# A change to a kernel

A Trainium2 kernel in raw Bass. Each change is traced through the code before it is run; then its result is given, and at the end why.

## The inputs

From the reference program:

~~~python
kernel_name = 'mk_metaformer_d1_conv_nchw256_r2_3d605d'
~~~

The reference program's inputs, by name, type and shape:

~~~text
x: float32 [16, 128, 32, 32]
L0_conv_m1_Win: float32 [2048, 1024]
L0_conv_m1_convw: float32 [1024, 1, 4]
L0_conv_m1_convb: float32 [1024]
L0_conv_m1_Wx: float32 [68, 1024]
L0_conv_m1_Wdt: float32 [1024, 64]
L0_conv_m1_bdt: float32 [1024]
L0_conv_m1_Alog: float32 [1024, 2]
L0_conv_m1_D: float32 [1024]
L0_conv_m1_Wout: float32 [1024, 1024]
L0_conv_m2_Win: float32 [2048, 1024]
L0_conv_m2_convw: float32 [1024, 1, 4]
L0_conv_m2_convb: float32 [1024]
L0_conv_m2_Wx: float32 [68, 1024]
L0_conv_m2_Wdt: float32 [1024, 64]
L0_conv_m2_bdt: float32 [1024]
L0_conv_m2_Alog: float32 [1024, 2]
L0_conv_m2_D: float32 [1024]
L0_conv_m2_Wout: float32 [1024, 1024]
L0_conv_ln1_g: float32 [1024]
L0_conv_ln1_b: float32 [1024]
L0_conv_ln2_g: float32 [1024]
L0_conv_ln2_b: float32 [1024]
L0_conv_W_mid: float32 [128, 128]
L0_conv_W_spa: float32 [1024, 1024]
L0_conv_b_spa: float32 [1024]
L0_conv_W_res: float32 [128, 128]
L0_ffn_W_gat: float32 [128, 16]
L0_ffn_att_src: float32 [4, 4]
L0_ffn_att_dst: float32 [4, 4]
L0_ffn_b_gat: float32 [16]
L0_ffn_ln_gamma: float32 [16]
L0_ffn_ln_beta: float32 [16]
L0_ffn_W1: float32 [4, 128, 256]
L0_ffn_b1: float32 [4, 256]
L0_ffn_W2: float32 [4, 256, 128]
L0_ffn_b2: float32 [4, 128]
L0_ffn_edge_index: int32 [2, 524288]
~~~

## The kernel

This version passes the check below. Parts that the changes do not touch are left out, as marked.

~~~python
from contextlib import ExitStack
import concourse.bass as bass
from concourse import mybir
ALU = mybir.AluOpType
ACT = mybir.ActivationFunctionType
AX = mybir.AxisListType
F32 = mybir.dt.float32
BF16 = mybir.dt.bfloat16
I32 = mybir.dt.int32
P = 128
LOG_P = 7
B, C, S = 16, 128, 1024
# ... lines 13 to 16 left out
QW = 512
# ... lines 18 to 22 left out
BINS = M // P
HEADS, EXP = 4, 4
# ... lines 25 to 38 left out
FR = 64
LOG_FR = 6
LOG_2FR = 7
FD = 48
LOG_GROUP = 5
THIRD = 21846
WIDE = 2 * FR
# ... lines 46 to 48 left out
SUMS = HEADS * (EXP + 1)
OUTS = SUMS + HEADS
class Chain:
    def __init__(self, eng, sem, base=0):
        self.eng, self.sem, self.base, self.n = eng, sem, base, 0
# ... lines 54 to 66 left out
    def end(self, per):
        assert self.n == per, (self.n, per)
def sort_plan():
    plan = []
    for k in range(1, LOG_E + 1):
        if k >= LOG_F:
            plan.append((FLIP, LOG_F - 1, k - LOG_F))
        if k > LOG_F:
            plan.append((TURN, LOG_F - 1, 0))
            plan += [(UP, LOG_F - 1, b) for b in range(k - LOG_F - 1, -1, -1)]
            plan += [(UP, LOG_F - 1 if b < LOG_F - 1 else b - 1, b) for b in range(LOG_F - 1, LOG_P - 1, -1)]
            plan.append((TURN, LOG_F - 1, 0))
        for b in range((LOG_P if k > LOG_F else k) - 1, -1, -1):
            plan.append((BOTH, k, b) if k < LOG_F else (UP, LOG_F - 1 if b < LOG_F - 1 else b - 1, b))
    return plan
def sides(keys, s, b, half):
    r = 1 << b
    if s > b:
        at = keys.rearrange("p (n s m b r) -> p n s m b r", s=2, m=1 << (s - b - 1), b=2, r=r)
        return [at[:, :, half, :, x, :] for x in range(2)]
    at = keys.rearrange("p (b s r) -> p b s r", b=2, s=2)
    return [at[:, x, half, :] for x in range(2)]
# ... lines 89 to 92 left out
UNITS = 6
HEAD = 8
# ... lines 95 to 98 left out
STEPS = TOK_AT + B + 2
PRE_TICKS = (2,) * 4 + (4, 5) * 6
EARLY_TICKS = (4,) * 15
TICKS = 3
PACKETS = 7
# ... lines 104 to 109 stand in the diff
NO_NODE = 1 << 30
PADS = -(-FIRST_LAST // P)
NQ_ALL = B * S // QW
SLOTS = 7
AHEAD = 8
# ... lines 115 to 120 left out
def sort_places(plan):
    stages, groups = {}, {}
    tick, turn, last = 0, 0, None
    places = [(b - B, q) for b in range(B) for q in range(PRE_TICKS[b])]
    firsts = []
    for t in range(STEPS):
        firsts.append(len(places))
        places += [(t, q) for q in range(EARLY_TICKS[t] if t < len(EARLY_TICKS) else TICKS)]
    for n, (kind, _, _) in enumerate(plan):
        if kind == TURN:
            t, q = last
            first = PACKETS * (t + 1) + TURN_LAG[min(q, TICKS - 1)]
            for g in range(KF // QW):
                groups[divmod(first + g, PACKETS)] = (turn, g)
            turn += 1
            tick = firsts[t + 2] + (1 if q >= TICKS - 1 else 0)
        elif kind == FLIP:
            stages.setdefault(last, []).append(n)
        else:
            last = places[tick]
# ... lines 141 to 143 left out
def unit_chunks(t, y):
    s, d = divmod(t - OUT_AT, KC)
    at = UNITS * d + UNITS // 3 * y
    return [4 * KC * s + u for u in range(at, at + UNITS // 3) if u < 4 * KC and 0 <= s < NI]
def program(nc, a, stop=99):
# ... lines 149 to 151 left out
    def sem(name):
        return ctx.enter_context(nc.semaphore(name))
# ... lines 154 to 156 left out
    with ctx:
        stage = ctx.enter_context(ExitStack())
        def sb(name, shape, dt, where=None):
            return (where or ctx).enter_context(nc.sbuf_tensor(name, shape, dt))
        def ps(name, shape, dt, where=None):
            return (where or ctx).enter_context(nc.psum_tensor(name, shape, dt))
        sorted_d, first_d, len_d, sums_d, r_d, sz_d, xt_d, v_d, tab_d = (
            scr[k] for k in ("sorted", "first", "len", "sums", "r", "sz", "xt", "v", "tab"))
        s_passed = sem("s_passed")
        def wait_apart(eng, *waits):
            for sem_, n in waits:
                eng.wait_ge(sem_, n)
            eng.sem_inc(s_passed, 1)
# ... lines 170 to 178 stand in the diff
        key_at = sb("key_at", [P, 1], I32)
        b_at = sb("b_at", [P, 1], I32)
        big = sb("big", [P, 3 * KC * QW], F32)
        tok_t = sb("tokens", [P, B, S], F32)
        tokens = tok_t[:].rearrange("p b n -> p (b n)")
# ... lines 184 to 187 left out
        edge_k = big[:, 6 * FR:7 * FR].bitcast(I32)
        back = big[:, 7 * FR:8 * FR]
        one_f = big[:, 8 * FR:8 * FR + WIDE]
        at = 8 * FR + WIDE
        n_start, lo_cap, bin_f, n_edge, next_lo = (big[:, at + n:at + n + 1] for n in range(5))
# ... lines 193 to 199 stand in the diff
            drop = work[:, 5 * WIDE + 1:6 * WIDE + 2]
            n_drop = merge_k[0]
            edge_f = work[:, 6 * WIDE + 2:6 * WIDE + 2 + FR]
            node_i = work[:, 3 * WIDE:3 * WIDE + FR].bitcast(I32)
            loop_k = work[:, 3 * WIDE + FR:4 * WIDE].bitcast(I32)
            node_x = work[:, 0:FR + 1].bitcast(I32)
            edge_i = work[:, WIDE:WIDE + FR].bitcast(I32)
            v.tensor_copy(lo_at[:, y], next_lo)
            v.memset(half_k[:, WIDE:WIDE + 1], 0)
# ... lines 209 to 213 left out
            for to, op in ((merge_k[0][:, 0:FR], ALU.min), (merge_k[0][:, FR:WIDE], ALU.max)):
                last = v.scalar_tensor_tensor(out=to, in0=edge_k.bitcast(F32), scalar=cap,
# ... lines 216 to 223 left out
            merged = kept[:, 0].bitcast(I32)
            odd, next_one = (merge_k[n][:].bitcast(I32) for n in range(2))
            ck(v.tensor_scalar(half_k[:, 0:WIDE], merged, KEY_LAST, None, ALU.logical_shift_right))
            v.tensor_scalar(odd, half_k[:, 0:WIDE], 1, None, ALU.bitwise_and)
            ck(v.scalar_tensor_tensor(out=next_one, in0=half_k[:, 0:WIDE], scalar=1.0, in1=half_k[:, 1:WIDE + 1],
                                      op0=ALU.add, op1=ALU.is_equal))
            ck(v.tensor_tensor(drop[:, 1:WIDE + 1], next_one, odd, ALU.is_gt))
            yield
            ck(v.tensor_tensor_scan(n_drop[:], one_f, drop[:, 0:WIDE], 0.0, ALU.mult, ALU.add))
# ... lines 233 to 235 left out
            for b in range(LOG_FR):
                d = 1 << b
                ck(v.tensor_scalar(hop_k, kept_i[:, 1], b, 1, ALU.logical_shift_right, ALU.bitwise_and), wait_apart)
                ck(v.copy_predicated(kept[:, :, 0:WIDE - d], hop_k[:, d:WIDE].unsqueeze(1)
                                     .to_broadcast([P, 2, WIDE - d]), kept[:, :, d:WIDE]))
                yield
            merged = kept_i[:, 0, 0:FR]
            v.tensor_scalar(src_at[:, y], merged, M - 1, None, ALU.bitwise_and)
            v.tensor_scalar(node_x[:, 0:1], next_lo, float((KEY_BIAS >> KEY_DST) - 1), None, ALU.add)
            v.tensor_scalar(node_x[:, 1:FR + 1], merged, KEY_DST, None, ALU.logical_shift_right)
            ck(v.tensor_scalar(edge_i, merged, LOG_M, 1, ALU.logical_shift_right, ALU.bitwise_and))
            yield
            if width < FR:
                v.memset(starts[:, y, width:FR], 0.0)
            v.tensor_tensor(starts[:, y, 0:width], node_x[:, 1:width + 1], node_x[:, 0:width], ALU.subtract)
            ck(v.tensor_copy(edge_f[:], edge_i))
            v.tensor_scalar(dummy[:, y], edge_f[:], BIG, -BIG, ALU.mult, ALU.add)
            v.tensor_reduce(n_start, starts[:, y, 0:width], AX.X, ALU.add)
            ck(v.tensor_reduce(n_edge, edge_f[:, 0:width], AX.X, ALU.add))
            v.tensor_copy(n_start_i[:, y], n_start)
            v.tensor_tensor(next_lo, next_lo, n_start, ALU.add)
            ck(v.tensor_tensor(row_pos[:], row_pos[:], n_edge, ALU.add))
            ck(v.tensor_copy(key_at[:], row_pos[:]))
            v.sem_inc(s_idx, 1)
            yield
        s_key = sem("s_key")
        s_idx = sem("s_idx")
        s_const = sem("s_const")
        x_in = a["x"].rearrange("b c h w -> b c (h w)")
        plan = sort_plan()
        stages, groups = sort_places(plan)
        turns = [n for n, step in enumerate(plan) if step[0] == TURN]
        done_at = [0]
        for kind, _, _ in plan:
            done_at.append(done_at[-1] + {UP: 4, BOTH: 4, FLIP: 2, TURN: 0}[kind])
        def keys_in(n):
            return sum(1 for kind, _, _ in plan[:n] if kind != FLIP) % 2
        def half_done(n, half):
            kind, s, _ = plan[n - 1]
            return done_at[n - 1] + (done_at[n] - done_at[n - 1]) // 2 * (half + 1) if s == LOG_F - 1 else done_at[n]
        with ExitStack() as st, nc.Block() as block:
            w = [{k: a[f"m{m}_{k}"] for k in ("WinT", "convw", "convb", "WxT", "WdtT", "bdt", "Alog", "D", "WoutT")}
# ... lines 278 to 409 left out
            def dt_use(j, b=None):
                s, jj = divmod(j, KC)
                per = KC + 1 + 2 * NST
                return per * s + (1 if jj == 0 else 1 + 2 * NST + jj) if b is None else per * s + (2 + b if b >= 0 else 0)
# ... lines 414 to 426 left out
            first_hop = big[:, big_at:big_at + WIDE].bitcast(I32)
# ... lines 428 to 444 left out
            def _(sp):
                def load_in(n):
                    if n < 2 * NJ:
# ... lines 448 to 451 left out
                        at = (j % KC) * P + z * S
                        sp.dma_start(w_in[:, n % WIN], w[layer(j // KC)]["WinT"].rearrange("(k p) n -> p k n", p=P)
                                     [:, :, at:at + P]).then_inc(s_win[n % WIN], 16)
# ... lines 455 to 461 left out
                def load_dt(j):
                    if 0 <= j < NJ:
                        if j >= 2:
                            sp.wait_ge(s_dtm, dt_use(j - 2) + 1)
                        at = (j % KC) * P
                        sp.dma_start(w_dt[:, j % 2], w[layer(j // KC)]["WdtT"][:, at:at + P]).then_inc(s_wdt[j % 2], 16)
                def load_x(m):
                    sp.dma_start(w_x[:], w[m]["WxT"].rearrange("(k p) n -> p k n", p=P)).then_inc(s_wx, 16)
                def load_ln(m):
                    for to, name in ((ln_g, "g"), (ln_b, "b")):
                        sp.dma_start(to, a[f"ln{m + 1}_{name}"].rearrange("(o n) -> o n", o=1).partition_broadcast(P)
# ... lines 473 to 533 left out
                for t in range(STEPS):
# ... lines 535 to 564 left out
                    if n is not None and n < B:
# ... lines 566 to 625 left out
            def _(g):
# ... lines 627 to 639 left out
                for x in range(3):
                    if x == 2:
                        g.wait_ge(s_rowi, 2)
                    g.indirect_dma_start(row_of[x].bitcast(I32), None,
                                         sorted_d[0:NE, :].rearrange("(r c) o -> r (c o)", c=KF),
                                         bass.IndirectOffsetOnAxis(ap=row_i[:, x:x + 1], axis=0)).then_inc(s_rows, 16)
# ... lines 646 to 661 left out
                for b in range(B):
                    if b == DIRECT:
                        g.wait_ge(s_oc, 4 * KC * (NI - 1))
                        g.wait_ge(s_at, 1)
                        g.indirect_dma_start(edge_k, None, sorted_d[:, :],
                                             bass.IndirectOffsetOnAxis(ap=key_at[:, 0:1], axis=0)).then_inc(s_key, 16)
# ... lines 668 to 688 left out
            def _(t_):
# ... lines 690 to 852 left out
            def _(s_):
# ... lines 854 to 1040 left out
            def _(v):
# ... lines 1042 to 1065 left out
                def sort_stage(n):
                    kind, s, b = plan[n]
                    x = keys_in(n)
                    for half in range(2):
                        if n and plan[n - 1][0] == TURN:
                            v.wait_ge(s_tev, turns.index(n - 1) * GB + GB // 2 * (half + 1))
                        elif n and plan[n - 1][1] == s:
                            v.wait_ge(s_cmp, done_at[n - 1] + (done_at[n] - done_at[n - 1]) // 2 * (half + 1))
                        elif not half:
# ... lines 1075 to 1141 left out
                def norm_second(n):
# ... lines 1143 to 1146 left out
                    v.tensor_scalar(sn, out_ps[:, 2 * (n % 2):2 * (n % 2) + 2].rearrange("p h n -> p (h n)"),
                                    mv[:, n % 2, 0:1], rstd[:, 0:1], ALU.subtract, ALU.mult).then_inc(s_ls, 1)
# ... lines 1149 to 1194 left out
                for n in range(8):
                    op = v.tensor_scalar(bit_i[:, n:n + 1], gray_i[:], n, 1, ALU.logical_shift_right, ALU.bitwise_and)
                ck(op)
                v.tensor_scalar(sign[:], bit_i[:], -2.0, 1.0, ALU.mult, ALU.add)
                ck(v.tensor_scalar(bin_key[:, 0:1], part_i[:], LOG_P + KEY_DST, None, ALU.logical_shift_left))
                v.tensor_scalar(gray_i[:], part_i[:], 1.0, None, ALU.add)
                ck(v.tensor_scalar(bin_key[:, 0:1], bin_key[:, 0:1], KEY_BIAS, None, ALU.bitwise_or))
                for n, x in ((1, part_i), (2, gray_i)):
                    v.tensor_scalar(bin_key[:, n:n + 1], x[:], LOG_P + KEY_LAST, LAST_KEY, ALU.logical_shift_left,
                                    ALU.bitwise_or)
                ck(v.tensor_scalar(bin_key[:, 3:4], gray_i[:], LOG_P + KEY_DST, KEY_BIAS, ALU.logical_shift_left,
# ... lines 1206 to 1209 left out
                first = keys[0][:]
                high = keys[1][:].bitcast(I32)
                v.wait_ge(s_edges, 32)
                ck(v.tensor_scalar(first, src_i, 0.0, float(M), ALU.is_lt, ALU.mult))
                v.tensor_scalar(high, dst_i, LOG_M, None, ALU.logical_shift_right)
                ck(v.tensor_tensor(first, src_i, first, ALU.add))
                v.tensor_scalar(dst_i, dst_i, M - 1, None, ALU.bitwise_and)
                ck(v.tensor_scalar(high, high, 1.0, None, ALU.min))
                ck(v.scalar_tensor_tensor(out=dst_i, in0=high, scalar=float(M), in1=dst_i, op0=ALU.mult, op1=ALU.max))
                v.scalar_tensor_tensor(out=high, in0=first, scalar=float(M - 1), in1=high, op0=ALU.is_ge, op1=ALU.max)
                ck(v.tensor_scalar(src_i, first, float(M - 1), 0.0, ALU.min, ALU.max))
                ck(v.tensor_scalar(first.bitcast(I32), dst_i, KEY_DST, KEY_BIAS | KEY_EDGE, ALU.logical_shift_left,
                                   ALU.bitwise_or))
                ck(v.tensor_tensor(first.bitcast(I32), first.bitcast(I32), src_i, ALU.bitwise_or))
                ck(v.tensor_scalar(dst_i, dst_i, KEY_LAST, LAST_KEY, ALU.logical_shift_left, ALU.bitwise_or))
                v.copy_predicated(first, high, dst_i.bitcast(F32)).then_inc(s_keys, 1)
# ... lines 1226 to 1234 left out
                first_merge = merge(v, Chain(v, s_early), 0, FR, first_work, first_hop)
                for t in range(STEPS):
                    if t == FIRST_MERGE:
                        v.wait_ge(s_key, 16)
# ... lines 1239 to 1268 left out
                    if t == SEARCH + 2:
                        v.wait_ge(s_rows, 32)
                        rows_before(0)
                        v.sem_inc(s_rowi, 1)
                        rows_before(1)
                    if t == SEARCH + 3:
                        v.wait_ge(s_rows, 48)
                        rows_before(2)
                        ck(v.scalar_tensor_tensor(out=ends_f[:], in0=row_f[:], scalar=float(KF), in1=n_in[:],
                                                  op0=ALU.mult, op1=ALU.add))
# ... lines 1279 to 1284 stand in the diff
                        v.wait_ge(s_lend, 48)
                        ends = len_row.rearrange("x o p -> x (o p)")
                        ck(v.tensor_tensor(len_f, ends[:, 2 * P:3 * P], ends[:, P:2 * P], ALU.subtract))
                        ck(v.tensor_reduce(b_over[:], len_f, AX.X, ALU.max))
                        ck(v.tensor_scalar(b_over[:], b_over[:], float(FR - 1 - FIRST_LAST), float(FR), ALU.add, ALU.max))
                        ck(v.tensor_copy(lists_i[:], b_over[:]))
                        ck(v.tensor_scalar(lists_i[:], lists_i[:], LOG_FR, None, ALU.logical_shift_right))
                        v.sem_inc(s_rnd, 1)
# ... lines 1293 to 1305 left out
        s_gc = sem("s_gc")
        s_last = sem("s_last")
        s_more = sem("s_more")
        s_list = sem("s_list")
        s_got = [sem("s_got0"), sem("s_got1")]
        s_mch = sem("s_mch")
# ... lines 1312 to 1317 stand in the diff
        s_packed = sem("s_packed")
        s_block = sem("s_block")
        s_app = sem("s_app")
        s_free = sem("s_free")
        s_turned = sem("s_turned")
# ... lines 1323 to 1337 left out
        at = 3 * EXP * QW
        found = tokens[:, at:at + BINS * OUTS].rearrange("p (n x) -> p n x", x=OUTS)
        at += BINS * OUTS
        rows_n = tokens[:, at:at + BINS * ROW].rearrange("p (n x) -> p n x", x=ROW)
        spare_ring = tokens[:, at:at + EXP * QW]
        at += BINS * ROW
        more_at = at
        more = tokens[:, at:at + BINS * SUMS].rearrange("p (n h e) -> p n h e", h=HEADS, e=EXP + 1)
        at += BINS * SUMS
        two = tokens[:, at:at + 2 * BINS * HEADS].rearrange("p (x n h) -> p x n h", x=2, h=HEADS)
        at += 2 * BINS * HEADS
        base = tokens[:, at:at + BINS * HEADS].rearrange("p (n h) -> p n h", h=HEADS)
        with ExitStack() as st, nc.Block() as block:
            F1 = FR + 1
            work = sb("work", [P, BINS // 8 * FR], F32, st)
            same = work[:].rearrange("p (n f) -> p n f", f=FR)
# ... lines 1354 to 1360 left out
            sum_cap = sb("sum_cap", [P, 1], F32, st)
            out_at = sb("out_at", [P, 2, 1], I32, st)
            b_first = sb("b_first", [P, FIRST_LAST + 1], I32, st)
# ... lines 1364 to 1373 left out
            hold0 = sb("hold0", [P, HEADS, F1], F32, st)
            hold1 = sb("hold1", [P, HEADS, F1], F32, st)
            a_dst = sb("a_dst", [P, HEADS, F1], F32, st)
            sink = sb("sink", [P, HEADS, F1], F32, st)
            logit = sb("logit", [P, HEADS, F1], F32, st)
            peak = sb("peak", [P, HEADS, F1], F32, st)
# ... lines 1380 to 1382 left out
            keep_ps = ps("keep_ps", [P, 3 * QW], F32, st)
            keep = keep_ps[:, 0:SUMS * F1].rearrange("p (h e f) -> p h e f", h=HEADS, e=EXP + 1)
            add = sb("add", [P, HEADS, EXP + 1, F1], F32, st)
            run = sb("run", [P, OUTS, F1], F32, st)
            dist_f = sb("dist_f", [P, FR], F32, st)
            dist = sb("dist", [P, FR], I32, st)
            hop_ps = ps("hop_ps", [P, QW], I32, st)
# ... lines 1390 to 1395 stand in the diff
            big_at += 2 * FR * OUTS
            w1 = big[:, big_at:big_at + EXP * D2].rearrange("p (e f) -> p e f", e=EXP)
            big_at += EXP * D2
            w2 = big[:, big_at:big_at + EXP * FH * P].rearrange("p (e f d) -> p e f d", e=EXP, f=FH)
            big_at += EXP * FH * P
# ... lines 1401 to 1410 left out
            hop_k = hop_ps[:, 0:WIDE]
            of_edge = [b_mark.bitcast(F32), keep_ps[:, SUMS * F1:SUMS * F1 + WIDE]]
            of_edge = [x.rearrange("p (h f) -> p h f", f=FR) for x in of_edge]
            list_w = run[:].rearrange("p x f -> p (x f)")[:, 0:FIRST_LAST].bitcast(I32)
            list_f = keep_ps[:, 0:FIRST_LAST + 1]
            list_i = list_f.bitcast(I32)
            def rounds(eng):
                return eng.value_load(rounds_i[0:1, 0:1], min_val=1, max_val=(NE + P + 2 * FD) // (2 * FD))
# ... lines 1419 to 1421 left out
            def _(sp):
# ... lines 1423 to 1449 left out
                for used in first_sems:
                    sp.sem_clear(used)
            @block.tensor
            def _(t):
# ... lines 1454 to 1464 left out
                for n in range(NQ_ALL * EXP):
# ... lines 1466 to 1469 left out
                    t.matmul(y_ps[:, n % 2], ident[0:1, 0:1].to_broadcast([1, P]),
                             b2[:, e, :].unsqueeze(1).to_broadcast([1, QW // P, P]), start=True, stop=False)
# ... lines 1472 to 1479 left out
            def _(g):
                g.iota(sum_cap[:], pattern=[[0, 1]], base=TR - FR, channel_multiplier=TR,
                       allow_small_or_imprecise_dtypes=True).then_inc(s_gc, 1)
                def load_keys():
                    g.indirect_dma_start(edge_k, None, sorted_d[:, :],
                                         bass.IndirectOffsetOnAxis(ap=key_at[:, 0:1], axis=0)).then_inc(s_key, 16)
                def load_first_last():
                    g.indirect_dma_start(b_first[:, 0:FIRST_LAST], None, sorted_d[:, :],
                                         bass.IndirectOffsetOnAxis(ap=b_at[:, 0:1], axis=0)).then_inc(s_last, 16)
# ... lines 1489 to 1494 stand in the diff
                                             bass.IndirectOffsetOnAxis(ap=src_at[:, y, t:t + 1], axis=0))\
                            .then_inc(s_got[y], 16)
                def append(y):
                    g.indirect_dma_start(sums_d[:, :], bass.IndirectOffsetOnAxis(ap=out_at[:, y, 0:1], axis=0),
                                         sums[:, y].rearrange("p f x -> p (f x)"), None).then_inc(s_app, 16)
                def prepare():
                    load_first_last()
                    g.iota(b_node[:], pattern=[[1, BINS]], base=0, channel_multiplier=BINS)
                    g.iota(list_w, pattern=[[1 << LOG_LIST, FIRST_LAST]], base=1 << LOG_LIST, channel_multiplier=0)
                    g.iota(place_f[:], pattern=[[1, BINS]], base=0, channel_multiplier=0,
                           allow_small_or_imprecise_dtypes=True).then_inc(s_gc, 1)
                def more_lists():
                    with g.Fori(0, lists(g)):
# ... lines 1508 to 1530 stand in the diff
                    pair(False)
                g.wait_ge(s_block, 1)
                append(1)
                wait_apart(g, (s_app, 32 * n + 32 * PAIRS + 16))
# ... lines 1535 to 1544 stand in the diff
                    for n in range(0, BINS, part):
                        mark = b_mark[:, n:n + part].bitcast(F32).unsqueeze(2).to_broadcast([P, part, FR])
                        ck(v.tensor_tensor(same[:], key, mark, ALU.is_equal))
                        ck(v.tensor_reduce(n_same[:, n:n + part], same[:], AX.X, ALU.add))
                    ck(v.tensor_tensor(n_last[:], n_last[:], n_same[:], ALU.add))
                def count_first(ck):
                    n_all = FIRST_LAST
                    node, bit, node_f, far_f, here, gone = (work[:, n * BINS:(n + 1) * BINS] for n in range(6))
                    word = [work[:, n * BINS:(n + 1) * BINS].bitcast(I32) for n in (6, 7)]
                    bit, far = bit.bitcast(I32), node.bitcast(I32)
                    gone = gone.bitcast(I32)
                    v.tensor_scalar(list_at[:], bin_f, float(LAST_KEY >> KEY_LAST), None, ALU.add)
                    v.memset(gone, NO_NODE)
                    ck(v.tensor_scalar(b_first[:, 0:n_all], b_first[:, 0:n_all], KEY_LAST, None, ALU.logical_shift_right))
                    v.memset(b_first[:, n_all:n_all + 1], BINS)
                    v.memset(list_f[:, 0:1], 0.0)
                    ck(v.tensor_scalar(b_first[:, 0:n_all], b_first[:, 0:n_all], list_at[:, 0:1], float(BINS), ALU.subtract,
                                       ALU.min))
                    ck(v.tensor_tensor(list_f[:, 1:n_all + 1], b_first[:, 1:n_all + 1], b_first[:, 0:n_all], ALU.is_equal))
                    v.tensor_scalar(b_first[:, 0:n_all], b_first[:, 0:n_all], NODE_AT, None, ALU.logical_shift_left)
                    ck(v.tensor_tensor_scan(list_f[:, 0:n_all], one_f[:, 0:1].to_broadcast([P, n_all]), list_f[:, 0:n_all], 0.0,
# ... lines 1566 to 1569 left out
                    v.tensor_scalar(n_nodes[:], n_nodes[:], -1.0, float(n_all), ALU.mult, ALU.add)
                    ck(v.tensor_tensor(list_w, list_w, b_first[:, 0:n_all], ALU.bitwise_or))
                    for b in range(LOG_LIST):
                        d = 1 << b
                        if d < n_all:
                            ck(v.tensor_scalar(list_i[:, 0:n_all], list_w, b, 1, ALU.logical_shift_right, ALU.bitwise_and))
                            ck(v.copy_predicated(list_w[:, 0:n_all - d], list_i[:, d:n_all], list_w[:, d:n_all]), wait_apart)
                    v.tensor_scalar(here, place_f[:], n_nodes[:, 0:1], None, ALU.is_lt)
                    ck(v.tensor_scalar(far, list_w[:, 0:BINS], NODE_AT, None, ALU.logical_shift_right))
                    ck(v.tensor_tensor(far_f, far, place_f[:], ALU.subtract))
                    ck(v.tensor_tensor(far, far_f, here, ALU.mult))
                    v.tensor_scalar(bit, here, -1.0, 1.0, ALU.mult, ALU.add)
                    ck(v.tensor_scalar(word[0], list_w[:, 0:BINS], NO_NODE - (1 << LOG_LIST), None, ALU.bitwise_and))
                    ck(v.tensor_tensor(word[0], word[0], far, ALU.bitwise_or))
                    ck(v.copy_predicated(word[0], bit, gone), wait_apart)
                    for n, b in enumerate(range(LOG_P - 1, -1, -1)):
# ... lines 1586 to 1588 left out
                        ck(v.tensor_scalar(bit, old, b, 1, ALU.logical_shift_right, ALU.bitwise_and))
                        ck(v.copy_predicated(new, bit, gone), wait_apart)
                        ck(v.copy_predicated(new[:, d:BINS], bit[:, 0:BINS - d], old[:, 0:BINS - d]), wait_apart)
                    last = word[LOG_P % 2]
                    v.tensor_scalar(far, last, NODE_AT, None, ALU.logical_shift_right)
                    ck(v.tensor_scalar(bit, last, LOG_LIST, (1 << LOG_LIST) - 1, ALU.logical_shift_right, ALU.bitwise_and))
                    ck(v.tensor_tensor(here, far, place_f[:], ALU.is_equal))
                    ck(v.tensor_tensor(node_f, here, bit, ALU.mult))
                    ck(v.tensor_tensor_scan(far_f, node_f, node_f, 0.0, ALU.max, ALU.max))
                    v.tensor_copy(n_last[:, 0:1], far_f[:, 0:1])
                    ck(v.tensor_tensor(n_last[:, 1:BINS], far_f[:, 1:BINS], far_f[:, 0:BINS - 1], ALU.subtract))
                def count_more():
                    with v.Fori(0, lists(v)) as i:
                        ck = Chain(v, s_list)
                        ck(v.tensor_scalar(b_pos[:], b_pos[:], float(FR), float(NE), ALU.add, ALU.min))
                        ck(v.tensor_copy(b_at[:], b_pos[:]))
                        v.sem_inc(s_more, 1)
                        v.wait_ge(s_last, 16 * i + 32)
                        count(ck, b_k[:])
                        v.sem_clear(s_list)
                def spread(x, n):
                    return x.unsqueeze(1).to_broadcast([P, n, FR])
                def compute(ck, y, n):
                    row = by_value
                    start = starts[:, y]
                    v.tensor_scalar(hold0[:, :, 1:F1], spread(start, HEADS), -1.0, 1.0, ALU.mult, ALU.add)
                    ck(v.tensor_scalar(follows[:], start, -1.0, 1.0, ALU.mult, ALU.add))
                    v.tensor_scalar(sink[:, :, 1:F1], spread(start, HEADS), -BIG, None, ALU.mult)
                    ck(v.tensor_tensor_scan(dist_f[:], one_f[:, 0:FR], follows[:], 0.0, ALU.mult, ALU.add))
                    ck(v.tensor_tensor(dist[:], dist_f[:], start, ALU.mult))
                    for b in range(LOG_FR):
                        d = 1 << b
                        ck(v.tensor_scalar(hop[:, b], dist[:], b, 1, ALU.logical_shift_right, ALU.bitwise_and), wait_apart)
                        if b + 1 < LOG_FR:
                            ck(v.copy_predicated(dist[:, 0:FR - d], hop[:, b, d:FR], dist[:, d:FR]))
                    old = first_n[:, :, 0:FR]
                    for b in range(LOG_FR - 1, -1, -1):
# ... lines 1626 to 1628 left out
                        ck(v.copy_predicated(new[:, :, d:FR], hop[:, b, d:FR].unsqueeze(1).to_broadcast([P, HEADS, FR - d]),
                                             old[:, :, 0:FR - d]))
                        old = new
                    for b in range(LOG_2FR):
                        last = v.tensor_scalar(hop_n[:, b:b + 1], n_start_i[:, y], b, 1, ALU.logical_shift_right,
                                               ALU.bitwise_and)
                    ck(v.tensor_tensor(hold1[:, :, 1:F1], old, spread(start, HEADS), ALU.mult))
                    ck(v.tensor_tensor(hold1[:, :, 1:F1], hold1[:, :, 1:F1], spread(dummy[:, y], HEADS), ALU.add))
                    ck(v.tensor_tensor_scan(flat(a_dst), flat(hold0), flat(hold1), 0.0, ALU.mult, ALU.add), wait_apart)
                    for b in range(LOG_2FR):
                        d = 1 << b
                        ck(v.copy_predicated(first_n[:, :, 0:WINDOW - d], hop_n[:, b:b + 1].unsqueeze(2)
                                             .to_broadcast([P, HEADS, WINDOW - d]), first_n[:, :, d:WINDOW]), wait_apart)
                    v.wait_ge(s_turned, 1)
                    v.sem_clear(s_turned)
                    ck(v.tensor_tensor(logit[:, :, 1:F1], row[:, H16:H16 + HEADS], a_dst[:, :, 1:F1], ALU.add))
                    ck(v.scalar_tensor_tensor(out=logit[:, :, 1:F1], in0=logit[:, :, 1:F1], scalar=0.2,
                                              in1=logit[:, :, 1:F1], op0=ALU.mult, op1=ALU.max))
                    ck(v.tensor_tensor_scan(flat(peak), flat(sink), flat(logit), 0.0, ALU.add, ALU.max))
                    v.tensor_tensor(under[:], logit[:, :, 1:F1], peak[:, :, 1:F1], ALU.subtract).then_inc(s_under, 1)
                    ck(v.tensor_tensor(fall[:], peak[:, :, 0:FR], peak[:, :, 1:F1], ALU.subtract))
                    v.scalar_tensor_tensor(out=fall[:], in0=fall[:], scalar=0.0, in1=sink[:, :, 1:F1], op0=ALU.min,
                                           op1=ALU.add).then_inc(s_fall, 1)
                    v.wait_ge(s_w, 1)
                    v.sem_clear(s_w)
                    for x, two_heads in enumerate(of_edge):
                        last = v.tensor_tensor(add[:, 2 * x:2 * x + 2, 0:EXP, 1:F1],
                                               row[:, x * H16 // 2:(x + 1) * H16 // 2]
                                               .rearrange("p (h e) f -> p h e f", e=EXP),
                                               two_heads.unsqueeze(2).to_broadcast([P, 2, EXP, FR]), ALU.mult)
                    ck(last)
                    v.sem_inc(s_added, 1)
                    v.wait_ge(s_fell, 1)
                    v.sem_clear(s_fell)
                    v.wait_ge(s_free, 1)
                    v.sem_clear(s_free)
                    v.tensor_copy(run[:, SUMS:OUTS, 0:FR], peak[:, :, 0:FR])
                    ck(v.tensor_tensor_scan(run[:, 0:SUMS].rearrange("p x f -> p (x f)"), keep_r.rearrange("p x f -> p (x f)"),
                                            add_r.rearrange("p x f -> p (x f)"), 0.0, ALU.mult, ALU.add),
                       wait_apart)
                    for b in range(LOG_FR):
                        d = 1 << b
                        ck(v.copy_predicated(run[:, :, 0:FR - d], hop[:, b, d:FR].unsqueeze(1)
                                             .to_broadcast([P, OUTS, FR - d]), run[:, :, d:FR]), wait_apart)
                    ck(v.tensor_scalar(out_at[:, y], lo_at[:, y], bin_f[:, 0:1], sum_cap[:, 0:1], ALU.add, ALU.min))
                    v.sem_inc(s_packed, 1)
                    v.tensor_copy(logit[:, :, 0:1], peak[:, :, n:n + 1])
                    v.tensor_copy(add_r[:, :, 0:1], run[:, 0:SUMS, n:n + 1])
                    ck(v.tensor_copy(hold1[:, :, 0:1], a_dst[:, :, n:n + 1]))
                for x in (hold0, a_dst, peak, logit, add, hold1, n_last):
                    v.memset(x[:], 0.0)
                v.memset(sink[:], -BIG)
                v.memset(run[:].rearrange("p x f -> p (x f)")[:, FIRST_LAST:OUTS * F1], 0.0).then_inc(s_zero, 1)
                v.memset(sums[:, 1], 0.0).then_inc(s_block, 1)
                v.memset(sums[:, 0], 0.0).then_inc(s_free, 1)
                v.wait_ge(s_zero, 1)
                v.wait_ge(s_gc, 1)
                ck = Chain(v, s_mch)
                v.tensor_copy(out_at[:, 1], sum_cap[:])
                v.wait_ge(s_mw, 96)
                v.memset(first_n[:, :, P:WINDOW], 0.0)
                ck(v.tensor_copy(first_n[:, :, 0:P].rearrange("p h n -> p n h"), dst_n[:]))
                ck(v.tensor_scalar(b_pos[:], b_pos[:], float(FIRST_LAST - FR), None, ALU.add))
                v.sem_clear(s_mch)
                def loop_rounds(ck):
                    v.wait_ge(s_remd, 32)
                    ck(v.tensor_reduce(slots_f[:], rem_row[:], AX.X, ALU.max))
                    ck(v.tensor_scalar(slots_f[:], slots_f[:], float(2 * FD), float(2 * FD), ALU.add, ALU.max))
                    ck(v.tensor_copy(slots_i[:], slots_f[:]))
                    ck(v.tensor_scalar(slots_i[:], slots_i[:], LOG_GROUP, None, ALU.logical_shift_right))
                    ck(v.tensor_scalar(slots_i[:], slots_i[:], THIRD, None, ALU.mult))
                    ck(v.tensor_scalar(rounds_i[:], slots_i[:], 16, None, ALU.logical_shift_right))
                    v.sem_inc(s_count, 1)
                def own_and_last(ck):
# ... lines 1703 to 1706 left out
                    v.tensor_scalar(base, n_last[:].unsqueeze(2).to_broadcast(nodes), 0.0, -BIG, ALU.is_equal, ALU.mult)
                    v.tensor_tensor(two[:, 0], to_dst, a_src, ALU.add)
                    ck(v.tensor_tensor(two[:, 1], to_dst, row_last[:, H16:H16 + HEADS].unsqueeze(1).to_broadcast(nodes),
# ... lines 1710 to 1713 left out
                    ck(v.tensor_tensor(two, two, base.unsqueeze(1).to_broadcast([P, 2, BINS, HEADS]), ALU.subtract))
                    v.sem_inc(s_pre, 1)
                    v.wait_ge(s_pre, 2)
                    v.tensor_tensor(more[:, :, :, 0:EXP], rows_n[:, :, 0:H16].rearrange("p n (h e) -> p n h e", e=EXP),
                                    two[:, 0].unsqueeze(3).to_broadcast(four), ALU.mult)
                    ck(v.tensor_tensor(two[:, 1], two[:, 1], n_last[:].unsqueeze(2).to_broadcast(nodes), ALU.mult))
                    v.tensor_tensor(more[:, :, :, EXP:EXP + 1].rearrange("p n h o -> p n (h o)"), two[:, 0], two[:, 1], ALU.add)
                    ck(v.tensor_tensor(of_last_n, of_last[:].unsqueeze(1).to_broadcast(four),
                                       two[:, 1].unsqueeze(3).to_broadcast(four), ALU.mult))
                    ck(v.tensor_tensor(more[:, :, :, 0:EXP], more[:, :, :, 0:EXP], of_last_n, ALU.add))
                def pair(r, first):
                    ck = Chain(v, s_mch)
                    for y in range(2):
                        if first:
                            turn = r + y + 1 == 2 * PAIRS
                            merged(ck, r + y + 1, 1 - y, FD if turn else FR)
                            if r + y + 2 == 2 * PAIRS:
                                ck(v.scalar_tensor_tensor(out=rem[:], in0=next_lo, scalar=-1.0, in1=lo_cap,
                                                          op0=ALU.mult, op1=ALU.add))
                                ck(v.tensor_tensor(rem[:], rem[:], end_at[:], ALU.add))
                                ck(v.tensor_tensor(rem[:], rem[:], row_pos[:], ALU.subtract))
                                v.sem_inc(s_rem, 1)
                            if r + y == 0:
# ... lines 1737 to 1742 stand in the diff
                                count_more()
# ... lines 1744 to 1757 stand in the diff
                def outcome(n):
                    if 0 <= n < NQ_ALL * EXP:
                        g, e = divmod(n, EXP)
                        if g >= SLOTS and not e:
                            s.wait_ge(s_yst[g % SLOTS], 16 * (g // SLOTS))
# ... lines 1763 to 1775 left out
                def pair(i, work=(), got_before=0):
                    for y in range(2):
                        mine = list(work[y]) if work else []
                        wait_apart(s, (s_got[y], 16 * FR * i + 16 * FR if work else 16 * FD * i + got_before))
                        s.activation(by_value, got[:, y, :, 0:H16 + HEADS].rearrange("p f x -> p x f"), ACT.Copy).then_inc(s_turned, 1)
                        for n in mine[0:1]:
                            expert(n)
                        s.wait_ge(s_under, 1)
                        s.sem_clear(s_under)
                        s.activation(of_edge[0], under[:, 0:2], ACT.Exp)
                        s.activation(of_edge[1], under[:, 2:4], ACT.Exp).then_inc(s_w, 1)
                        s.activation(add[:, :, EXP, 1:F1], under[:], ACT.Exp)
                        s.wait_ge(s_fall, 1)
                        s.sem_clear(s_fall)
                        s.wait_ge(s_added, 1)
                        s.sem_clear(s_added)
                        s.activation(keep[:, :, :, 1:F1], fall[:].unsqueeze(2).to_broadcast([P, HEADS, EXP + 1, FR]),
                                     ACT.Exp).then_inc(s_fell, 1)
                        for n in mine[1:3]:
                            expert(n)
                        s.wait_ge(s_packed, 1)
                        s.sem_clear(s_packed)
                        wait_apart(s, (s_app, 16 * (2 * i + y) + 16))
                        s.activation(sums[:, y], run[:, :, 0:FR].rearrange("p x f -> p f x"),
                                     ACT.Copy).then_inc(s_copied, 1)
                        s.wait_ge(s_copied, 1)
                        s.sem_clear(s_copied)
                        s.sem_inc(s_block, 1)
                        s.sem_inc(s_free, 1)
                        for n in mine[3:]:
                            expert(n)
                share = [NQ_ALL * EXP * r // (2 * PAIRS) for r in range(2 * PAIRS + 1)]
                for i in range(PAIRS):
                    pair(i, [range(share[r], share[r + 1]) for r in (2 * i, 2 * i + 1)])
                outcome(NQ_ALL * EXP - 1)
                s.wait_ge(s_count, 1)
                with s.Fori(0, rounds(s)) as i:
                    pair(i + PAIRS, (), 16 * FR * PAIRS + 16 * FD - 16 * FD * PAIRS)
# ... lines 1814 to 1831 left out
        with ExitStack() as st, nc.Block() as block:
# ... lines 1833 to 1846 left out
            total = found[:, :, 0:SUMS].rearrange("p n (h e) -> p n h e", e=EXP + 1)
            top = found[:, :, SUMS:OUTS]
# ... lines 1849 to 1871 left out
            def _(sp):
# ... lines 1873 to 1901 left out
            def _(t):
# ... lines 1903 to 1919 left out
            def _(s):
# ... lines 1921 to 1945 left out
            def _(v):
                ck = Chain(v, s_nch)
                def spread(x, n):
                    return x.unsqueeze(2).to_broadcast([P, BINS, n])
                def param(i):
                    return params[:, i, :].unsqueeze(1).to_broadcast(wide)
# ... lines 1952 to 1954 left out
                v.tensor_tensor(below[:, 0], top, many[:], ALU.subtract)
                v.tensor_tensor(below[:, 1], base, many[:], ALU.subtract).then_inc(s_lead, 1)
                for i in range(EXP):
                    v.memset(rank[:, :, i:i + 1], float(EXP - 1 - i))
# ... lines 1959 to 1964 left out
                v.tensor_tensor(total, total, below[:, 0].unsqueeze(3).to_broadcast(five), ALU.mult)
                ck(v.tensor_tensor(more, more, below[:, 1].unsqueeze(3).to_broadcast(five), ALU.mult))
# ... lines 1967 to 1970 left out
                ck(v.tensor_tensor(agg[:], total[:, :, :, 0:EXP],
                                   rec[:].unsqueeze(3).to_broadcast([P, BINS, HEADS, EXP]), ALU.mult))
# ... lines 1973 to 1975 left out
                v.tensor_tensor(agg_f, agg_f, spread(vec[0][:], H16), ALU.subtract).then_inc(s_cent, 1)
# ... lines 1977 to 1980 left out
                v.sem_inc(s_nv, 1)
# ... lines 1982 to 1987 left out
                ck(v.tensor_tensor(score[:], score[:], shift[:].unsqueeze(1).to_broadcast([P, BINS, EXP]), ALU.add))
                ck(v.tensor_reduce(vec[0][:], score[:], AX.X, ALU.max))
                ck(v.tensor_tensor(e_score[:], score[:], spread(vec[0][:], EXP), ALU.subtract))
                v.sem_inc(s_nv, 1)
                for d in range(1, EXP):
                    ck(v.tensor_tensor(beats[:, :, 0:EXP - d], score[:, :, 0:EXP - d], score[:, :, d:EXP], ALU.is_ge))
                    ck(v.tensor_tensor(rank[:, :, d:EXP], rank[:, :, d:EXP], beats[:, :, 0:EXP - d], ALU.add))
                    ck(v.tensor_tensor(rank[:, :, 0:EXP - d], rank[:, :, 0:EXP - d], beats[:, :, 0:EXP - d], ALU.subtract))
# ... lines 1996 to 2003 left out
                def fourths(q):
                    if q < NQ_ALL:
# ... lines 2006 to 2011 left out
                        v.tensor_tensor(fourth[:, q % 2].rearrange("p (c d) -> p c d", d=P), y[:, 3],
                                        g_tok[:, 3, j:j + CH].unsqueeze(2).to_broadcast([P, CH, P]),
# ... lines 2014 to 2034 left out
SCRATCH = (("sorted", (NE + PADS * P, 1), I32), ("first", (P, 1), F32), ("len", (3, P), F32),
# ... lines 2036 to 2069 left out
~~~

## The check

Each version is built for the chip and then run in the instruction-level simulator with its race detector on. The run must end, and the outputs must be finite and agree with the reference within bounds. A version can fail by a data race, a semaphore race, a deadlock, NaN or inf, wrong values, a read of memory that it has not written, or a refusal by the build. The simulator fills memory that was never written with NaN and refuses most reads of bytes that still belong to an earlier tile.

## Change 1, to the kernel above

~~~diff
--- before.py
+++ after.py
@@ -104,6 +104,8 @@
 TURN_LAG = (0, 2, 4)
 WIN, WOUT = 3, 4
 PAIRS = 8
+LIST = 2 * PAIRS * FR
+LIST_AT = 6 * WIDE + 2 + FR
 FIRST_LAST = 1152
 LOG_LIST = 11
 NODE_AT = 22
@@ -170,9 +172,11 @@
         ident = sb("ident", [P, P], F32)
         eps5 = sb("eps5", [P, 1], F32)
         eps6 = sb("eps6", [P, 1], F32)
-        places = sb("places", [P, 4], F32)
+        places = sb("places", [P, 8], F32)
         row_pos, b_pos, end_at = (places[:, n:n + 1] for n in range(3))
         b_over = places[0:1, 3:4]
+        list_from, list_shift = places[:, 4:5], places[:, 5:6]
+        list_from_i, list_shift_i = (places[:, n:n + 1].bitcast(I32) for n in (6, 7))
         bin_key = sb("bin_key", [P, 4], I32)
         rounds_i = sb("rounds_i", [1, 1], I32)
         lists_i = sb("lists_i", [1, 1], I32)
@@ -193,7 +197,7 @@
         lo_at = big[:, at + 5:at + 7].rearrange("p (y o) -> p y o", o=1)
         n_start_i = big[:, at + 7:at + 9].bitcast(I32).rearrange("p (y o) -> p y o", o=1)
         big_at = at + 16
-        def merge(v, ck, y, width, work, hop_k):
+        def merge(v, ck, y, width, work, hop_k, edge_k=edge_k):
             merge_k = [work[:, n * WIDE:(n + 1) * WIDE] for n in range(2)]
             kept = work[:, 2 * WIDE:4 * WIDE].rearrange("p (x f) -> p x f", x=2)
             half_k = work[:, 4 * WIDE:5 * WIDE + 1].bitcast(I32)
@@ -1279,6 +1283,8 @@
                         v.sem_inc(s_len, 1)
                         v.tensor_copy(row_pos[:], ends_f[:, 0:1])
                         ck(v.tensor_copy(b_pos[:], ends_f[:, 1:2]))
+                        v.tensor_copy(list_from[:], row_pos[:])
+                        v.tensor_copy(list_from_i[:], row_pos[:])
                         v.tensor_copy(key_at[:], row_pos[:]).then_inc(s_at, 1)
                         v.tensor_copy(b_at[:], b_pos[:])
                     if t == SEARCH + 6:
@@ -1312,6 +1318,8 @@
         s_fall = sem("s_fall")
         s_fell = sem("s_fell")
         s_zero = sem("s_zero")
+        s_all = sem("s_all")
+        s_counted = sem("s_counted")
         s_nw = sem("s_nw")
         s_w = sem("s_w")
         s_added = sem("s_added")
@@ -1390,6 +1398,8 @@
             hop = hop_ps[:, 0:LOG_FR * FR].rearrange("p (b f) -> p b f", f=FR)
             b_mark = hop_ps[:, LOG_FR * FR:QW]
             hop_n = keep_ps[:, SUMS * F1 + WIDE:SUMS * F1 + WIDE + LOG_2FR].bitcast(I32)
+            list_k = work[:, LIST_AT:LIST_AT + P].bitcast(I32)
+            list_bit = keep_ps[:, SUMS * F1 + WIDE + LOG_2FR:SUMS * F1 + WIDE + LOG_2FR + LOG_P].bitcast(I32)
             of_last_n = got.rearrange("p y f x -> p (y f x)")[:, 0:BINS * H16]\
                 .rearrange("p (n h e) -> p n h e", h=HEADS, e=EXP)
             sums = big[:, big_at:big_at + 2 * FR * OUTS].rearrange("p (y f x) -> p y f x", f=FR, x=OUTS)
@@ -1489,6 +1499,9 @@
                 def load_last():
                     g.indirect_dma_start(b_k[:], None, sorted_d[:, :],
                                          bass.IndirectOffsetOnAxis(ap=b_at[:, 0:1], axis=0)).then_inc(s_last, 16)
+                def load_list():
+                    g.indirect_dma_start(b_first[:, 0:LIST], None, sorted_d[:, :],
+                                         bass.IndirectOffsetOnAxis(ap=list_from_i, axis=0)).then_inc(s_all, 16)
                 def gather(y, n, first=0):
                     for t in range(first, n):
                         g.indirect_dma_start(got[:, y, t, :], None, tab_d[:, :],
@@ -1508,23 +1521,29 @@
                         g.wait_ge(s_more, 1)
                         g.sem_clear(s_more)
                         load_last()
-                def pair(first, begin=False):
+                def pair(first, begin=False, end=False):
                     for y in range(2):
                         g.wait_ge(s_idx, 1)
                         g.sem_clear(s_idx)
-                        load_keys()
+                        if begin and not y or end and y or not first:
+                            load_keys()
                         if begin and not y:
                             gather(y, HEAD)
                             prepare()
                             gather(y, FR, HEAD)
+                        elif begin:
+                            gather(y, HEAD)
                             more_lists()
+                            g.wait_ge(s_counted, 1)
+                            load_list()
+                            gather(y, FR, HEAD)
                         else:
                             gather(y, FR if first else FD)
                         g.wait_ge(s_block, 1)
                         g.sem_clear(s_block)
                         append(1 - y)
                 for i in range(PAIRS):
-                    pair(True, i == 0)
+                    pair(True, i == 0, i == PAIRS - 1)
                 g.wait_ge(s_count, 1)
                 n = rounds(g)
                 with g.Fori(0, n):
@@ -1535,10 +1554,34 @@
                 g.sem_inc(s_appended, 1)
             @block.vector
             def _(v):
-                def merged(ck, r, y, width):
-                    v.wait_ge(s_key, 16 * r + 16)
-                    for _ in merge(v, ck, y, width, work, hop_k):
-                        pass
+                def picked(ck, r):
+                    v.tensor_scalar(list_shift[:], row_pos[:], list_from[:, 0:1], float(P - 1 - FR * r), ALU.subtract,
+                                    ALU.add)
+                    at = FR * r - (P - 1)
+                    ck(v.tensor_copy(list_k[:, 0:P - 1], b_first[:, at:at + P - 1]))
+                    ck(v.tensor_scalar(list_shift_i[:], list_shift[:], 0.0, None, ALU.max))
+                    for b in range(LOG_P):
+                        last = v.tensor_scalar(list_bit[:, b:b + 1], list_shift_i[:], b, 1, ALU.logical_shift_right,
+                                               ALU.bitwise_and)
+                    ck(last, wait_apart)
+                    here = b_first[:, at:at + P - 1 + FR]
+                    for b in range(LOG_P - 1, -1, -1):
+                        d = 1 << b
+                        n = FR + d - 1
+                        ck(v.copy_predicated(list_k[:, 0:n], list_bit[:, b:b + 1].to_broadcast([P, n]), here[:, d:n + d]),
+                           wait_apart)
+                        here = list_k
+                def merged(ck, r, y, width, loads=None):
+                    if loads is None and 2 <= r < 2 * PAIRS:
+                        if r == 2:
+                            v.wait_ge(s_all, 16)
+                        picked(ck, r)
+                        for _ in merge(v, ck, y, width, work, hop_k, list_k[:, 0:FR]):
+                            pass
+                    else:
+                        v.wait_ge(s_key, loads if loads is not None else 32 if r == 1 else 48)
+                        for _ in merge(v, ck, y, width, work, hop_k):
+                            pass
                 def count(ck, keys):
                     part = BINS // 8
                     key = keys.bitcast(F32).unsqueeze(1).to_broadcast([P, part, FR])
@@ -1737,6 +1780,7 @@
                                 v.wait_ge(s_last, 16)
                                 v.wait_ge(s_gc, 2)
                                 count_first(ck)
+                                v.sem_inc(s_counted, 1)
                                 v.memset(keep_ps[:, 0:SUMS * F1], 0.0)
                                 ck(v.tensor_scalar(b_mark, b_node[:], KEY_LAST, LAST_KEY, ALU.logical_shift_left,
                                                    ALU.bitwise_or))
@@ -1744,14 +1788,14 @@
                             if turn:
                                 loop_rounds(ck)
                         else:
-                            merged(ck, r + y + 1, 1 - y, FD)
+                            merged(ck, 0, 1 - y, FD, r + 16 * y + 64)
                         compute(ck, y, FR if first else FD)
                     v.sem_clear(s_mch)
                 for i in range(PAIRS):
                     pair(2 * i, True)
                 v.wait_ge(s_count, 1)
                 with v.Fori(0, rounds(v)) as i:
-                    pair(2 * i + 2 * PAIRS, False)
+                    pair(32 * i, False)
                 own_and_last(Chain(v, s_mch))
             @block.scalar
             def _(s):
~~~

### Trace

**Step 1. The diff, hunk by hunk.**
- Constants: `LIST` = 2·8·64 = 1024; `LIST_AT` = 6·128+2+64 = 834.
- `places` grows to 8 columns. It holds `list_from`, `list_shift` and integer twins in columns 4 to 7.
- `merge` takes `edge_k` as a parameter.
- SEARCH block: two copies of `row_pos` are added.
- Semaphores `s_all` and `s_counted` are added.
- `list_k` is in `work`; `list_bit` is in `keep_ps`.
- `load_list` is an indirect DMA into `b_first[:, 0:1024]`.
- gpsimd `pair`: `load_keys` becomes conditional; `more_lists` moves to y=1, with a wait on `s_counted`.
- Vector: `picked` is added, and `merged` chooses between the list and `s_key`.
- `s_counted` is incremented after `count_first`.
- Loop rounds: the wait value becomes `r + 16 * y + 64` with r = 32·i.

**Step 2. Space and layout.** `places` grows by 16 bytes per partition. Taking M = 16384 from B·S (the line of M is left out), BINS is 128 and `work` has 1024 columns. `list_k` is 834:962, and `merge` uses up to 770+64 = 834, so there is no overlap. `count_first` uses all of `work`, but runs before the first `picked`. `list_bit` starts at 20·65+128+7 = 1435 and ends at 1442, inside 1536 and just past `hop_n`. It is 4 bytes wide, which the Trainium skill requires for a VectorE write to PSUM.

**Step 3. Is `keep_ps` bank 2 touched by ScalarE during `picked`?** ScalarE writes `of_edge[1]` before `s_w` and `keep` before `s_fell`. The vector engine waits for both in `compute`, before the next `merged`. ScalarE touches `keep_ps` again only after `s_under` of the next `compute`, so this closes.

**Step 4. Window arithmetic.** For r=2, `at` = 1 and the shift is offset+127−128. For r=15, `at` = 833 and the slice ends at 833+127+64 = 1024 = `LIST`. The offset is at most 64·r, so the shift is at most 127 and seven bits hold it. At b=6, n=127 and the source is `here[64:191]`. At b=5, n=95 from `list_k[32:127]`. At b=0, n=64 from `list_k[1:65]`. Every source lies in a written range. A negative shift is clamped to 0; that means at least 128 non-edge entries were kept, so the partition's nodes appear spent and the keys there are past its own list. The cap lines are partly left out.

**Step 5. Does the int32 `tensor_copy` keep bits above 2^24?** The VectorE page describes moving bf16 data reinterpreted as INT32 as the same bytes, which supports an exact copy. The fp32-internal remark leaves a small doubt. `copy_predicated` on int32 is already used with `NO_NODE` = 2^30.

**Step 6. `b_first` and its load.** `count_first` waits for `s_last` 16, rewrites `b_first`, and ends through `ck`. Then `v.sem_inc(s_counted, 1)` runs; gpsimd does `g.wait_ge(s_counted, 1)` and `load_list()`. The vector engine waits for `s_all` 16 at r=2. Other users of `b_first` may stand in left-out lines. `list_from_i` is written before the block changes, and the `s_counted` signal also follows it.

**Step 7. `s_key` values.** First merge 16. The load at i=0, y=0 gives 32, matching r=1. The load at i=7, y=1 gives 48, matching r=16. The loop gives 64 and 80, then with r=32 gives 96 and 112. All agree.

**Step 8. First-pair deadlock?** gpsimd y=0 gathers, prepares, waits for `s_block` (set initially) and appends. The vector engine needs `s_key` 32, `s_last` 16 and `s_gc` 2, all issued there. In y=1 gpsimd takes `s_idx` of merge 1, gathers HEAD and serves `s_more`, for which `count_more` signals. No cycle appears.

**Step 9. What did the removed `load_keys` order?** Each merge ends with `v.sem_inc(s_idx, 1)`, and gpsimd does `g.wait_ge(s_idx, 1)` then `g.sem_clear(s_idx)`. Before, gpsimd issued the key load after the clear, and the next merge began with a wait for `s_key`. Each increment was therefore after the previous clear. Call vector iteration k: merge k+1 and its increment, then compute k. Call gpsimd iteration k: wait and clear for merge k, gather k, wait and clear `s_block`, append k−1.
- Merge 2's increment comes after `s_all`, which gpsimd issues after clearing merge 1's. Ordered.
- Merge 3's increment (vector iteration 2) must follow gpsimd's clear for merge 2, at the start of gpsimd iteration 2. `merged` with r=3 goes straight to `picked`: `if r == 2` is false and `s_key` is not waited for.

**Step 10. Can compute 1 supply that order?** It waits for these:
- `s_turned`, which ScalarE raises after all of `s_got[1]`; that follows gather 1 in gpsimd iteration 1.
- `s_w` and `s_fell`, which follow the vector engine's own signals.
- `s_free`, raised by ScalarE after copying block 0, beside `s_block`.

None depends on gpsimd having passed its `s_block` wait, issued append(0), or reached iteration 2. ScalarE's wait for `s_app` before copying block 1 does depend on append(0). Its `s_free` is needed only inside compute 2, after merge 3 has already incremented `s_idx`. ScalarE also raises `s_block` before `s_free` for block 0, but gpsimd's reaction to it is not awaited by the vector engine.

**Step 11. Consequence, by values.** After merge 2, `s_idx` is 1. If gpsimd is still before its wait, merge 3 makes it 2; gpsimd's wait of 1 is then met and the clear removes both, so the next wait could starve. If gpsimd is quick, the values stay correct. The same gap recurs in a middle trip: merge 9's increment against the clear for merge 8. It lasts to merge 15. Merge 16 is ordered again by `s_key` 48. In left-out `merge` lines another wait on gpsimd could exist, but the printed lines show none.

**Step 12. Data side of the same gap.** `src_at[:, y]` rewritten by merge k+2 was read by gather k, whose completion reached the vector engine through `s_turned`. `key_at` is read only by guarded loads. `out_at` is rewritten after `s_free`. These hold.

**Step 13. Forecast.** The window, layout and `s_key` counts hold. The fault met first should be the `s_idx` increment by merge 3, unordered with gpsimd's wait and clear for merge 2. It exists in the ordering on every schedule, while a lost count and hang is only possible on some. A semaphore race report is the expected failure.

Verdict before the run: it fails with a semaphore race (chance of passing: 10 in 100).

### Result

The version failed with a data race.

~~~text
RaceCondition: Single-core race (core 0)
READ(out_at) without proper synchronization with prior op WRITE(out_at) which is DVE instruction #2750, but this READ is only synchronized with DVE instructions through #2748.
Prior Instruction I-18914 : DVE TensorCopy wait:S[s_gc]>=1 out=[dt.int32@out_at_set+1:[[2, 128], [1, 1]]] in=[dt.float32@sum_cap_set:[[1, 128], [1, 1]]] 
Current Instruction I-15549 :  PL DMACopy out=[dt.float32@scratch_sums_set:[[24, 32768], [1, 24]]] in=[dt.float32@big_set+6544:[[12288, 128], [1, 1536]], dt.int32@out_at_set+1:[[2, 128], [1, 1]], R[Pool_last_index_15547]] queue=qPoolDynamic mode=Copy oob_is_err=True cce_op=AluOpType.bypass single_packet=False ant_dge_precooked=False  update:S[s_app]+=16
~~~

## Trying a fix

In `append(1)`, GpSimd DMA I-15549 reads `out_at[:, 1]`, synchronized with DVE only through #2748. The writer, I-18914 or DVE #2750, is the copy from `sum_cap`. By code order, #2748 is likely the `sums[:, 1]` memset raising `s_block`. Formerly `more_lists()` preceded that append and waited for `s_more`, raised after the copy; moving it to y=1 exposed the gap. `s_block` must cover both writes, so the copy should raise it.

Dropping middle key loads also leaves merge 3's `s_idx` increment unordered with the clear for merge 2, as steps 9 to 11 show, and likewise through merge 15. Rising counts without those clears supply the order. One clear in the last first-form trip remains, before the load that merge 16 awaits through `s_key` 48.

~~~diff
--- before.py
+++ after.py
@@ -1522,8 +1522,9 @@
                         g.sem_clear(s_more)
                         load_last()
-                def pair(first, begin=False, end=False):
+                def pair(first, begin=False, end=False, at=0):
                     for y in range(2):
-                        g.wait_ge(s_idx, 1)
-                        g.sem_clear(s_idx)
+                        g.wait_ge(s_idx, at + y + 1 if first else 1)
+                        if end and y or not first:
+                            g.sem_clear(s_idx)
                         if begin and not y or end and y or not first:
                             load_keys()
@@ -1544,5 +1545,5 @@
                         append(1 - y)
                 for i in range(PAIRS):
-                    pair(True, i == 0, i == PAIRS - 1)
+                    pair(True, i == 0, i == PAIRS - 1, 2 * i)
                 g.wait_ge(s_count, 1)
                 n = rounds(g)
@@ -1723,10 +1724,10 @@
                 v.memset(sink[:], -BIG)
                 v.memset(run[:].rearrange("p x f -> p (x f)")[:, FIRST_LAST:OUTS * F1], 0.0).then_inc(s_zero, 1)
-                v.memset(sums[:, 1], 0.0).then_inc(s_block, 1)
+                v.memset(sums[:, 1], 0.0)
                 v.memset(sums[:, 0], 0.0).then_inc(s_free, 1)
                 v.wait_ge(s_zero, 1)
                 v.wait_ge(s_gc, 1)
                 ck = Chain(v, s_mch)
-                v.tensor_copy(out_at[:, 1], sum_cap[:])
+                v.tensor_copy(out_at[:, 1], sum_cap[:]).then_inc(s_block, 1)
                 v.wait_ge(s_mw, 96)
                 v.memset(first_n[:, :, P:WINDOW], 0.0)
~~~

The first append now follows both the memset and the index copy. The copy needs only `s_gc` 1, raised at the start of the GpSimd block, so no cycle appears. `s_idx` rises from 1 to 16 and is cleared once, before the load that merge 16 awaits. The main risks are a left-out use of `s_idx`, and a fault in the new list code that the first race hid, such as the int32 copy of large keys. Chance of passing: 72 in 100.

The patched version passed the check.

The run confirms that the patched version passes; it was not run on a chip. Raising `s_block` from the index copy cures the reported race and keeps the whole change. The first append's gate now also follows the `s_zero` and `s_gc` waits. The `s_idx` hunks rest on the trace's ordering argument; no message named that fault and no run tested them alone. No further place shows in the printed lines.

## Why change 1 failed

A semaphore orders only what precedes its increment; the message and the code both bear this out. The opening `s_idx` wait of that trip could not help: merge 1 needs a key load that Pool issues in the same trip, so the increment is the first merge's, from the earlier block.

Before the change, `lists_i` guaranteed the protection: it comes from a maximum with `float(FR)` shifted by `LOG_FR`, so `more_lists()` made at least one trip.

The repair holds because the Vector queue is strict FIFO and the increment fires on completion, so one increment on the later copy covers the earlier `sums[:, 1]` memset too. A chip lacks the order in the failing version as well, so a stale index could misplace the scatter. The many gathers issued before the append make that unlikely (not run).

The trace in hindsight. Step 12 closed the cell with "`out_at` is rewritten after `s_free`. These hold." It looked at later rewrites and left out the initial `tensor_copy`. Step 8 went through this very trip ("waits for `s_block` (set initially) and appends") but checked only for deadlock. Step 9 asked what the removed `load_keys` had ordered; no step asked that of the moved `more_lists()`. Listing append's operands, `sums` and `out_at`, against the printed start-up lines would have shown the copy behind both memsets.

The gap of steps 9 to 11 stands on the printed lines, though the message does not name it. In the patched version the middle trips no longer clear `s_idx`; Pool waits for rising counts. An increment that such a wait did not count follows, on the vector engine, those that it counted, and is therefore safe. Step 13 wrongly ranked this fault first, since the reported one lies in Pool's first trip.

To carry over. When a block containing semaphore waits is moved past a DMA, check each operand of that DMA, the index column included: its last compute writer (and, for what the DMA overwrites, its earlier compute readers) must be covered by an increment that a remaining wait of the issuing engine requires, by a barrier that drains both engines, or, for the issuing engine's own compute, by an explicit drain, start-up writes too.
